# First-batch input load split by row tile, and the last batch's second output projection finished and stored in two halves

A Trainium2 kernel in raw Bass, reviewed for correctness before it was run.

## The reference

~~~python
import numpy as np
import jax
import jax.numpy as jnp
def _softmax(x, axis=-1):
    return jax.nn.softmax(x, axis=axis)
def _gelu(x):
    return jax.nn.gelu(x, approximate=True)
def _silu(x):
    return jax.nn.silu(x)
def _sigmoid(x):
    return jax.nn.sigmoid(x)
def _layernorm(x, axis=-1, eps=1e-05):
    m = jnp.mean(x, axis=axis, keepdims=True)
    v = jnp.var(x, axis=axis, keepdims=True)
    return (x - m) / jnp.sqrt(v + eps)
def _scatter_add(tgt, idx, src, axis=0):
    return tgt.at[idx].add(src)
def _segment_sum(src, seg, n):
    return jax.ops.segment_sum(src, seg, n)
kernel_name = 'mk_recurrent_d1_jaxref_r4_831326'
def setup_inputs(seed: int=0):
    np.random.seed(seed)
    _w = jnp.asarray
    def _L0_attn_setup():
        import jax, jax.numpy as jnp
        import numpy as np
        from math import sqrt
        EMBED_DIM = 256
        NUM_HEADS = 16
        HEAD_DIM = EMBED_DIM // NUM_HEADS
        CAUSAL = True
        key = jax.random.key(seed)
        ks = jax.random.split(key, 5)
        B, S, E = (2, 512, EMBED_DIM)
        x = jax.random.normal(ks[0], (B, S, E), dtype=jnp.float32)
        scale = 1.0 / sqrt(E)
        Wq = jax.random.normal(ks[1], (E, E), dtype=jnp.float32) * scale
        Wk = jax.random.normal(ks[2], (E, E), dtype=jnp.float32) * scale
        Wv = jax.random.normal(ks[3], (E, E), dtype=jnp.float32) * scale
        Wo = jax.random.normal(ks[4], (E, E), dtype=jnp.float32) * scale
        return {'x': x, 'Wq': Wq, 'Wk': Wk, 'Wv': Wv, 'Wo': Wo}
    _L0_attn_in = _L0_attn_setup()
    def _L0_ffn_setup():
        import jax, jax.numpy as jnp
        import numpy as np
        DIM = 256
        HIDDEN = 768
        SCALE = 1.0 / 127.0
        def _dequant(w_int, dtype):
            return w_int.astype(dtype) * jnp.asarray(SCALE, dtype)
        key = jax.random.key(seed)
        k_x, k_g, k_u, k_d = jax.random.split(key, 4)
        x = jax.random.normal(k_x, (4, 512, DIM), dtype=jnp.float32)
        w_gate = jax.random.randint(k_g, (HIDDEN, DIM), -127, 128, dtype=jnp.int32)
        w_up = jax.random.randint(k_u, (HIDDEN, DIM), -127, 128, dtype=jnp.int32)
        w_down = jax.random.randint(k_d, (DIM, HIDDEN), -127, 128, dtype=jnp.int32)
        return {'x': x, 'w_gate': w_gate, 'w_up': w_up, 'w_down': w_down}
    _L0_ffn_in = _L0_ffn_setup()
    _d = {'L0_attn_x': _L0_attn_in['x'], 'L0_attn_Wq': _L0_attn_in['Wq'], 'L0_attn_Wk': _L0_attn_in['Wk'], 'L0_attn_Wv': _L0_attn_in['Wv'], 'L0_attn_Wo': _L0_attn_in['Wo'], 'L0_ffn_w_gate': _L0_ffn_in['w_gate'], 'L0_ffn_w_up': _L0_ffn_in['w_up'], 'L0_ffn_w_down': _L0_ffn_in['w_down']}
    _x0 = _d['L0_attn_x']
    _d['L0_attn_x'] = jax.random.normal(jax.random.fold_in(jax.random.key(seed), 1), (16, 512, 256), dtype=_x0.dtype)
    del _x0
    return _d
def reference(L0_attn_x, L0_attn_Wq, L0_attn_Wk, L0_attn_Wv, L0_attn_Wo, L0_ffn_w_gate, L0_ffn_w_up, L0_ffn_w_down):
    def _L0_attn_ref(x, Wq, Wk, Wv, Wo):
        import jax, jax.numpy as jnp
        import numpy as np
        from math import sqrt
        EMBED_DIM = 256
        NUM_HEADS = 16
        HEAD_DIM = EMBED_DIM // NUM_HEADS
        CAUSAL = True
        B, S, E = x.shape
        H, D = (NUM_HEADS, HEAD_DIM)
        def proj(W):
            y = jnp.einsum('bse,fe->bsf', x, W)
            return y.reshape(B, S, H, D).transpose(0, 2, 1, 3)
        q, k, v = (proj(Wq), proj(Wk), proj(Wv))
        scores = jnp.einsum('bhsd,bhtd->bhst', q, k)
        if CAUSAL:
            mask = jnp.triu(jnp.ones((S, S), dtype=bool), k=1)
            scores = jnp.where(mask, -jnp.inf, scores)
        attn = jax.nn.softmax(scores / sqrt(D), axis=-1)
        out = jnp.einsum('bhst,bhtd->bhsd', attn, v)
        out = out.transpose(0, 2, 1, 3).reshape(B, S, E)
        return jnp.einsum('bse,fe->bsf', out, Wo)
    def _L0_ffn_ref(x, w_gate, w_up, w_down):
        import jax, jax.numpy as jnp
        import numpy as np
        DIM = 256
        HIDDEN = 768
        SCALE = 1.0 / 127.0
        def _dequant(w_int, dtype):
            return w_int.astype(dtype) * jnp.asarray(SCALE, dtype)
        wg = _dequant(w_gate, x.dtype)
        wu = _dequant(w_up, x.dtype)
        wd = _dequant(w_down, x.dtype)
        gate = jnp.einsum('bsd,hd->bsh', x, wg)
        up = jnp.einsum('bsd,hd->bsh', x, wu)
        h = jax.nn.silu(gate) * up
        return jnp.einsum('bsh,dh->bsd', h, wd)
    x = L0_attn_x
    xn = _layernorm(x, axis=-1)
    s = _L0_attn_ref(xn, L0_attn_Wq, L0_attn_Wk, L0_attn_Wv, L0_attn_Wo)
    g = _silu(_L0_ffn_ref(xn, L0_ffn_w_gate, L0_ffn_w_up, L0_ffn_w_down))
    x = x + s * g
    return x
_drawn_inputs = setup_inputs
def setup_inputs(seed=0):
    import zlib
    import numpy as np
    out = dict(_drawn_inputs(seed))
    spreads = {}
    factors = {}
    for name, (base, spread) in spreads.items():
        noise = np.random.default_rng([zlib.crc32(name.encode()), seed]).standard_normal(out[name].shape)
        drawn = base * np.exp(spread * noise) if base else spread * noise
        out[name] = jnp.asarray(drawn.astype(out[name].dtype))
    for name, factor in factors.items():
        out[name] = (out[name] * factor).astype(out[name].dtype)
    return out
~~~

## The kernel before

This version passed the check below.

~~~python
import concourse.bass as bass
from concourse import mybir
from contextlib import ExitStack
FP32, F32R, BF16, INT32 = mybir.dt.float32, mybir.dt.float32r, mybir.dt.bfloat16, mybir.dt.int32
ACT = mybir.ActivationFunctionType
ALU = mybir.AluOpType
AX = mybir.AxisListType
P = 128
B, S, E = 16, 512, 256
H = 16
D = E // H
F = 768
KT = E // P
FT = F // P
TT = S // P
PAIRS = H // 2
HALF = 2 * P
STACK = 64
MROW = 3
VW = D + 1
SCALE_W = 1.0 / 127.0
SCALE_S = 1.0 / D ** 0.5
EPS = 1e-5
MASKED = -3.0e38
COUNT = dict(
    f_tr=2, d_xm=1, f_qk=4, f_v=2, f_gg=FT, f_gu=FT, f_dn=2, f_op=2, f_mt=2, f_sm=22, f_st=20, f_pv=12,
    d_ln=3, d_rs=1, d_rc=2, d_xn=1, d_xh=2, d_xl=2, d_qh=4, d_ql=4, d_v=2, d_t=FT, d_a=FT, d_h=FT,
    d_hh=FT, d_hl=FT, d_t2=2, d_g=2, d_y=2, d_fin=2, d_nmh=2, d_nml=2, d_sm=22, d_ex=20,
    d_mk=20, d_ov=4, d_on=2, d_oh=2, d_ol=2)
MAXIMA = [(i, range(j, j + together)) for first in (0, PAIRS // 2) for i, together in ((0, 4), (1, 2), (2, 1), (3, 1))
          for j in range(first, first + PAIRS // 2, together)]
PIECES = [[(0, 0, 0)], [(1, 0, 0)], [(0, 3, 384), (0, 1, 0)], [(1, 3, 384), (1, 1, 0)], [(0, 2, 0), (1, 2, 256)]]
RELEASED = dict(tr="d_xl", qk="d_ql", v="d_v", gg="d_a", gu="d_h", dn="d_g", op="d_y", mt="d_nml", sm="d_sm", st="d_ex")
RING = 7
SLOTS = 5
SCORES = 20
def table(text):
    units = [u.split() for u in text.split(",")]
    return [(kind, int(ahead), int(k), tuple(int(c) for c in "".join(at))) for kind, ahead, k, *at in units]
HEAD = table("""
    ld 1 0, la 0 0, lb 0 0, wt 0 0, tr 0 0 6, tr 0 1 1, wt 0 1, wt 0 2, qk 0 0 6, wt 0 3, qk 0 1 2, wt 0 4, gg 0 0 1, wt 0 5,
    ls 0 0, gg 0 1 5, gu 0 0 6, ls 0 1, wt 0 6, qk 0 2 2, qk 0 3 5, sm 0 0 34, mk 0 0 34, ls 0 2, sm 0 1 01, mk 0 1 01,
    gu 0 1 6, la 1 0, hs 0 0, sm 0 2 56, xr 0 0, mk 0 2 56, sm 0 3 23, mk 0 3 23, gg 0 2 4, lm 1 0, v 0 0 1, sm 0 4 56,
    mk 0 4 56, sm 0 5 23, mk 0 5 23, sm 0 6 01, sm 0 7 56, mk 0 6 01, mk 0 7 56, sm 0 8 34, sm 0 9 01, mk 0 8 34, mk 0 9 01,
    sm 0 10 34, mk 0 10 34, sm 0 11 56, fl 0 0, ls 0 3, mt 0 0 2, gu 0 2 3, sm 0 12 01, mk 0 11 56, gg 0 3 4, mk 0 12 01,
    v 0 1 2, sm 0 13 34, lt 1 0, hs 0 1, lc 1 0, mk 0 13 34, sm 0 14 56, ld 2 0, mk 0 14 56, hs 0 2, sm 0 15 01, mk 0 15 01,
    gg 0 4 2, st 0 0 56, st 0 1 34, st 0 2 01, fl 0 1, if 0 0, st 0 3 56, sm 0 16 34, mk 0 16 34, gu 0 3 2, sm 0 17 01,
    st 0 4 34, mk 0 17 01, pv 0 0, st 0 5 56, sm 0 18 01, mk 0 18 01, st 0 6 34, pv 0 1, lb 1 0, sm 0 19 56, la 2 0,
    st 0 7 12, mk 0 19 56, dn 0 0 0, gg 0 5 3, gu 0 4 2, st 0 8 56, sm 0 20 01, sm 0 21 34, mk 0 20 01, mk 0 21 34, pv 0 2,
    lx 1 0, lm 2 0, gu 0 5 2, lt 2 0, hs 0 3, pv 0 3, hs 0 4, pv 0 4, mt 0 1 1, qk 1 0 4, st 0 9 01, ls 1 0, qk 1 1 5,
    gg 1 0 2, gu 1 0 0, hs 0 5, gg 1 1 1, v 1 0 5, st 0 10 01, st 0 11 23, qk 1 2 6, st 0 12 01, sm 1 0 23, ls 1 1,
    mk 1 0 23, pv 0 5, sm 1 1 56, mk 1 1 56, gu 1 1 1, sm 1 2 23, mk 1 2 23, ls 1 2, sm 1 3 56, mk 1 3 56, lc 2 0, gg 1 2 4,
    st 0 13 01, sm 1 4 23, mk 1 4 23, pv 0 6, od 0 0, sm 1 5 01, lb 2 0, mk 1 5 01, sm 1 6 56, mk 1 6 56, st 0 14 23,
    qk 1 3 4, st 0 15 23, sm 1 7 01, ls 1 3, mk 1 7 01, dn 0 1 6, hs 1 0, gu 1 2 0, v 1 1 3, or 0 0, sm 1 8 56, mk 1 8 56,
    st 0 16 01, sm 1 9 34, mk 1 9 34, hs 1 1, pv 0 7, sm 1 10 01, hs 1 2, mk 1 10 01, sm 1 11 56, st 0 17 23, mk 1 11 56,
    pv 0 8, mt 1 0 1, gg 1 3 0, st 0 18 34, st 0 19 56, sm 1 12 12, mk 1 12 12, ob 0 0, on 0 0, pv 0 9, sm 1 13 34,
    mk 1 13 34, sm 1 14 12, mk 1 14 12, pv 0 10, sm 1 15 56, st 1 0 34, pv 0 11, mk 1 15 56, st 1 1 12, sm 1 16 34,
    mk 1 16 34, gg 1 4 0, sm 1 17 56, st 1 2 23, od 0 1, gu 1 3 1, os 0 0, gg 1 5 0, st 1 3 23, gu 1 4 4, mk 1 17 56,
    sm 1 18 01, mk 1 18 01, sm 1 19 23, mk 1 19 23, dn 1 0 4, gu 1 5 0, lx 2 0, or 0 1, pv 1 0, st 1 4 45, st 1 5 23,
    sm 1 20 01, zr 0 0, ob 0 1, pv 1 1, mk 1 20 01, st 1 6 56, qk 2 0 4, st 1 7 56, sm 1 21 01, mk 1 21 01, ls 2 0, hs 1 3,
    on 0 1, qk 2 1 3, gg 2 0 5, ls 2 1, mt 1 1 4, pv 1 2, v 2 0 0, st 1 8 23, pv 1 3, st 1 9 56, os 0 1, gu 2 0 4, qk 2 2 3,
    qk 2 3 2, st 1 10 01, sm 2 0 56, st 1 11 34, ls 2 2, mk 2 0 56, pv 1 4, ls 2 3, pv 1 5, od 1 0, st 1 12 56, sm 2 1 23,
    mk 2 1 23, st 1 13 01, sm 2 2 45, mk 2 2 45, hs 1 4, st 1 14 23, sm 2 3 01, mk 2 3 01, pv 1 6, sm 2 4 56, hs 1 5,
    mk 2 4 56, sm 2 5 34, st 1 15 12, mk 2 5 34, pv 1 7, pv 1 8, sm 2 6 01, sm 2 7 56, mk 2 6 01, st 1 16 23, mk 2 7 56,
    or 1 0, op 0 0 4, dn 1 1 1, gg 2 1 2, op 0 1 5, hs 2 0, sm 2 8 34, mk 2 8 34, sm 2 9 01, mk 2 9 01, st 1 17 56, pv 1 9,
    sm 2 10 23, mk 2 10 23, st 1 18 45, xr 1 0, st 1 19 01, gu 2 1 6, mt 2 0 4, sm 2 11 23, mk 2 11 23, sm 2 12 56,
    mk 2 12 56, hs 2 1, gg 2 2 1, sm 2 13 23, mk 2 13 23, v 2 1 4, sm 2 14 01, mk 2 14 01, sm 2 15 56, mk 2 15 56, st 2 0 23,
    pv 1 10""")
PERIOD = table("""
    ld 2 0, on 0 0, zr 0 0, ob 0 0, pv 0 11, sm 1 16 45, lt 2 0, st 1 1 01, la 2 0, st 1 2 23, mk 1 16 45, lm 2 0, gg 1 3 6,
    os 0 0, lc 2 0, gu 1 2 1, gg 1 4 2, st 1 3 34, pv 1 0, st 1 4 56, sm 1 17 01, st 1 5 34, mk 1 17 01, od 0 1, gu 1 3 2,
    sm 1 18 56, mk 1 18 56, hs 1 2, sm 1 19 01, st 1 6 34, mk 1 19 01, lb 2 0, pv 1 1, pv 1 2, sm 1 20 23, mk 1 20 23,
    st 1 7 56, sm 1 21 01, mk 1 21 01, pv 1 3, st 1 8 23, or 0 1, st 1 9 45, ob 0 1, gg 1 5 6, lx 2 0, gu 1 4 0, gu 1 5 3,
    dn 1 0 1, hs 1 3, mt 1 1 5, qk 2 0 2, on 0 1, hs 1 4, gg 2 0 0, qk 2 1 6, gu 2 0 5, hs 1 5, gg 2 1 1, qk 2 2 0, ls 2 0,
    os 0 1, dn 1 1 6, gu 2 1 5, ls 2 1, st 1 10 12, st 1 11 34, pv 1 4, pv 1 5, sm 2 0 01, mk 2 0 01, ls 2 2, sm 2 1 56,
    st 1 12 34, mk 2 1 56, op 0 0 2, sm 2 2 34, sm 2 3 01, mk 2 2 34, mk 2 3 01, qk 2 3 6, ls 2 3, op 0 1 2, hs 2 0,
    sm 2 4 34, st 1 13 01, od 1 0, sm 2 5 56, mk 2 4 34, mk 2 5 56, v 2 0 2, sm 2 6 34, mk 2 6 34, st 1 14 01, sm 2 7 56,
    mk 2 7 56, pv 1 6, sm 2 8 34, mk 2 8 34, st 1 15 12, xr 1 0, sm 2 9 56, mk 2 9 56, pv 1 7, st 1 16 34, sm 2 10 01,
    mk 2 10 01, or 1 0, pv 1 8, sm 2 11 56, st 1 17 23, mk 2 11 56, mt 2 0 0, gg 2 2 1, sm 2 12 34, st 1 18 56, mk 2 12 34,
    hs 2 1, v 2 1 2, st 1 19 01, sm 2 13 56, mk 2 13 56, pv 1 9, sm 2 14 23, mk 2 14 23, sm 2 15 01, st 2 0 56, mk 2 15 01,
    pv 1 10""")
TAIL = table("""
    sm 1 16 23, on 0 0, mk 1 16 23, st 1 1 45, ob 0 0, st 1 2 01, gu 1 2 6, pv 0 11, sm 1 17 45, mk 1 17 45, st 1 3 01,
    od 0 1, sm 1 18 23, mk 1 18 23, pv 1 0, os 0 0, sm 1 19 56, st 1 4 01, mk 1 19 56, st 1 5 34, pv 1 1, st 1 6 12,
    sm 1 20 56, mk 1 20 56, pv 1 2, hs 1 2, sm 1 21 01, mk 1 21 01, st 1 7 45, or 0 1, pv 1 3, mt 1 1 6, st 1 8 01,
    st 1 9 23, dn 1 0 4, gg 1 3 2, ob 0 1, st 1 10 56, pv 1 4, on 0 1, pv 1 5, st 1 11 34, od 1 0, os 0 1, st 1 12 01,
    gu 1 3 2, st 1 13 34, st 1 14 01, pv 1 6, st 1 15 23, st 1 16 01, pv 1 7, or 1 0, st 1 17 45, pv 1 8, st 1 18 12,
    st 1 19 34, ob 1 0, op 0 0 6, pv 1 9, pv 1 10, on 1 0, pv 1 11, od 1 1, op 0 1 1, os 1 0, gg 1 4 6, gg 1 5 3, hs 1 3,
    or 1 1, gu 1 4 3, gu 1 5 4, hs 1 4, hs 1 5, os 1 1, ob 1 1, xr 1 0, on 1 1, zr 0 0, zr 1 0, dn 1 1 4, op 1 0 6, op 1 1 1""")
BRANCH = [kind for kind, *_ in HEAD].index("if")
def build(nc, x, xT, wqT, wkT, wvT, woT, wgT, wuT, wdT, out, scratch_o, scratch_r, scratch_m):
    with ExitStack() as ctx:
        def sb(name, shape, dt=FP32):
            return ctx.enter_context(nc.sbuf_tensor(name, shape, dt))
        def sem(name):
            return ctx.enter_context(nc.semaphore(name))
        W = {w: [sb(f"w{w}_{part}", [P, k, n]) for part in ("hi", "lo")]
             for w, k, n in (("k", KT, E), ("q", KT, E), ("v", KT, E), ("g", KT, F), ("u", KT, F), ("d", FT, E), ("o", KT, E))}
        XR = sb("x_again", [P, TT, E])
        XIN = sb("x_in", [P, TT, E])
        XTR = sb("x_transposed", [P, KT, S])
        ROWS = sb("mean_and_rstd", [P, S, 2])
        STATS = sb("stats", [P, TT, 6])
        MV = sb("mv", [P, TT, 2])
        VAR = sb("var", [P, TT])
        MINUS_HALF = sb("minus_half", [P, TT])
        XT = [sb(f"xt_{part}", [P, KT, S]) for part in ("hi", "lo")]
        QKP = [sb(f"qk_{part}", [P, 2, S]) for part in ("hi", "lo")]
        QS = [sb(f"q_stack{i}", [P, PAIRS, S]) for i in range(2)]
        KS = [sb(f"k_stack{i}", [P, PAIRS, S]) for i in range(2)]
        V = [sb(f"v{i}", [P, TT, H, VW]) for i in range(2)]
        MX = sb("row_max", [P, 2, P])
        NM = [sb(f"neg_max_{part}", [64, P]) for part in ("hi", "lo")]
        PR = sb("probs", [P, SLOTS, 2, 512])
        O = sb("o", [P, S])
        OC = sb("o_compact", [P, S])
        SUMS = sb("sums", [64, 64])
        RSUMS = sb("sum_reciprocals", [64, 64])
        RDEN = sb("o_reciprocals", [P, S])
        OT = [sb(f"o_{part}", [P, KT, S]) for part in ("hi", "lo")]
        T = sb("gated", [P, 3, 2 * HALF])
        HT = [sb(f"h_{part}", [P, FT, HALF]) for part in ("hi", "lo")]
        GATES = sb("gates", [P, 2, TT, E])
        LOW = sb("low_parts", [P, 4])
        LOW1 = sb("low_parts_all", [1, 1])
        FLAG = sb("low_parts_used", [1, 1], INT32)
        IDF = sb("identity", [P, P])
        IDB = sb("half_identities_bf16", [P, 2 * P], BF16)
        MASK = sb("causal_mask", [P, 4, P + 64], BF16)
        ZERO = sb("zeros", [P, 512], BF16)
        PS = ctx.enter_context(nc.psum_tensor("bank", [P, RING, 512], FP32))
        PVB = ctx.enter_context(nc.psum_tensor("values", [P, 512], FP32))
        sems = {name: sem(name) for name in COUNT}
        s_flag = sem("s_flag")
        s_const, s_fixed = sem("s_const"), sem("s_fixed")
        s_w = {w: sem(f"s_w{w}") for w in W}
        c_wf, c_wh, c_wl = sem("c_wf"), sem("c_wh"), sem("c_wl")
        s_xr, s_sum, s_rst, s_xt, s_mr, s_bc = sem("s_xr"), sem("s_sum"), sem("s_rst"), sem("s_xt"), sem("s_mr"), sem("s_bc")
        s_x, s_out, s_zero, s_rows, s_ost = sem("s_x"), sem("s_out"), sem("s_zero"), sem("s_rows"), sem("s_ost")
        s_m = [sem(f"s_m{i}") for i in range(2)]
        s_stack = [sem(f"s_stack{i}") for i in range(4)]
        s_oc = [sem(f"s_oc{i}") for i in range(2)]
        def r(ap):
            return ap.bitcast(F32R)
        def both(banks):
            return PS[:, banks[0]:banks[1] + 1:banks[1] - banks[0], :]
        def nth(name, beta, k):
            return beta * COUNT[name] + k + 1
        def wait(e, s, value):
            if value > 0:
                e.wait_ge(s, value)
        def after(e, name, beta, k):
            wait(e, sems[name], nth(name, beta, k))
        def signal(ins, name):
            ins.then_inc(sems[name], 1)
        def parts_product(dst, lhs, rhs, start, stop, parts=((0, 0), (0, 1), (1, 0))):
            for j, (a, b) in enumerate(parts):
                last = nc.tensor.matmul(dst, r(lhs[a]), r(rhs[b]), start=start and j == 0,
                                        stop=stop and j == len(parts) - 1)
            return last
        def weights_split(e, beta, w):
            if beta == 0:
                wait(e, c_wl, ORDER.index(w) + 1)
        short = [False]
        def u_ld(en, e, beta, par, k, banks, prev):
            if en == "sp":
                if beta == 1:
                    after(e, "f_tr", 0, 1)
                after(e, "d_ln", beta - 1, 0)
                e.dma_start(XIN[:], x[beta].rearrange("(t p) e -> p t e" if beta == 0 else "(p t) e -> p t e", p=P)).then_inc(s_x, 16)
        def u_xr(en, e, beta, par, k, banks, prev):
            if en == "sp":
                wait(e, s_out, 32 * beta)
                e.dma_start(XR[:], x[beta].rearrange("(t p) e -> p t e", p=P)).then_inc(s_xr, 16)
        def u_la(en, e, beta, par, k, banks, prev):
            if en == "dve":
                wait(e, s_x, 16 * (beta + 1))
                for t in range(TT):
                    last = e.bn_stats(STATS[:, t, :], XIN[:, t, :])
                signal(last, "d_ln")
                after(e, "d_ln", beta, 0)
                wait(e, s_mr, 16 * (beta - 1))
                for t in range(TT):
                    last = e.bn_aggr(MV[:, t, :], STATS[:, t, :])
                signal(last, "d_ln")
                after(e, "d_ln", beta, 1)
                signal(e.tensor_scalar_add(VAR[:], MV[:, :, 1], EPS), "d_ln")
            elif en == "pool":
                after(e, "d_ln", beta, 2)
                wait(e, s_mr, 16 * (beta - 1))
                signal(e.tensor_tensor(MV[:, :, 1], VAR[:], MINUS_HALF[:], ALU.pow), "d_rs")
        def u_lm(en, e, beta, par, k, banks, prev):
            if en == "sp":
                after(e, "d_rs", beta, 0)
                e.dma_start(scratch_m.rearrange("(p t) j -> p t j", p=P), MV[:]).then_inc(s_mr, 16)
        def u_lc(en, e, beta, par, k, banks, prev):
            if en == "sp":
                wait(e, s_mr, 16 * beta)
                after(e, "d_xn", beta - 1, 0)
                e.dma_start(ROWS[:], scratch_m.rearrange("(o s) j -> o s j", o=1).to_broadcast([P, S, 2])).then_inc(s_bc, 16)
        def u_lt(en, e, beta, par, k, banks, prev):
            if en == "sp":
                after(e, "d_xl", beta - 1, 1)
                e.dma_start(XTR[:], xT[beta].rearrange("(k p) s -> p k s", p=P)).then_inc(s_xt, 16)
        def u_lb(en, e, beta, par, k, banks, prev):
            if beta == 0 and en == "dve":
                after(e, "d_rs", 0, 0)
                for t in range(TT):
                    last = e.tensor_scalar(XIN[:, t, :], XIN[:, t, :], MV[:, t, 0:1], MV[:, t, 1:2],
                                           ALU.subtract, ALU.mult)
                signal(last, "d_xn")
            elif beta > 0 and en == "pool":
                wait(e, s_xt, 16 * beta)
                wait(e, s_bc, 16 * beta)
                mean, rstd = [ROWS[:, :, j].rearrange("p (o s) -> p o s", o=1).to_broadcast([P, KT, S]) for j in range(2)]
                signal(e.tensor_tensor(XTR[:], XTR[:], mean, ALU.subtract), "d_xm")
                after(e, "d_xm", beta - 1, 0)
                signal(e.tensor_tensor(XTR[:], XTR[:], rstd, ALU.mult), "d_xn")
        def u_lx(en, e, beta, par, k, banks, prev):
            if en == "act":
                after(e, "d_xn", beta, 0)
                for name, last in (("f_qk", 3), ("f_v", 1), ("f_gg", FT - 1), ("f_gu", FT - 1)):
                    after(e, name, beta - 1, last)
                e.activation(r(XT[0][:]).rearrange("p k s -> p (k s)"), XTR[:].rearrange("p k s -> p (k s)"), ACT.Copy)\
                 .then_inc(sems["d_xh"], 2)
            elif en == "dve":
                after(e, "d_xh", beta, 1)
                e.tensor_tensor(r(XT[1][:]), XTR[:], XT[0][:], ALU.subtract).then_inc(sems["d_xl"], 2)
        def u_tr(en, e, beta, par, k, banks, prev):
            if en == "pe":
                after(e, "d_xn", beta, 0)
                prev(e)
                for t in range(TT):
                    last = e.transpose(PS[:, banks[0], t * P:(t + 1) * P], XIN[:, t, k * P:(k + 1) * P], IDF[:])
                signal(last, "f_tr")
            elif en == "act":
                after(e, "f_tr", beta, k)
                signal(e.activation(r(XT[0][:, k, :]), PS[:, banks[0], :], ACT.Copy), "d_xh")
            elif en == "dve":
                after(e, "d_xh", beta, k)
                signal(e.tensor_tensor(r(XT[1][:, k, :]), PS[:, banks[0], :], XT[0][:, k, :], ALU.subtract), "d_xl")
        def u_qk(en, e, beta, par, k, banks, prev):
            w, m = "kqkq"[k], k // 2
            if en == "pe":
                after(e, "d_xl", beta, 1)
                weights_split(e, beta, w)
                prev(e)
                for t in range(KT):
                    last = parts_product(PS[:, banks[0], :], [part[:, t, m * P:(m + 1) * P] for part in W[w]],
                                         [part[:, t, :] for part in XT], t == 0, t == KT - 1)
                signal(last, "f_qk")
            elif en == "act":
                after(e, "f_qk", beta, k)
                wait(e, s_stack[(k + 2) % 4], 48 * (beta + k // 2))
                signal(e.activation(r(QKP[0][:, k % 2, :]), PS[:, banks[0], :], ACT.Copy), "d_qh")
            elif en == "dve":
                after(e, "d_qh", beta, k)
                signal(e.tensor_tensor(r(QKP[1][:, k % 2, :]), PS[:, banks[0], :], QKP[0][:, k % 2, :], ALU.subtract), "d_ql")
        def u_ls(en, e, beta, par, k, banks, prev):
            if en == "sp":
                m = k // 2
                after(e, "d_ql", beta, k)
                half = slice(m * PAIRS // 2, (m + 1) * PAIRS // 2)
                stack, order = ((KS[par], (0, 0, 1)), (QS[par], (0, 1, 0)))[k % 2]
                for n, part in enumerate(order):
                    e.dma_start(stack[n:P:4, half, :], QKP[part][:, k % 2, :]).then_inc(s_stack[k], 16)
        def u_v(en, e, beta, par, k, banks, prev):
            if en == "pe":
                after(e, "d_xl", beta, 1)
                weights_split(e, beta, "v")
                prev(e)
                for j in range(2):
                    t = 2 * k + j
                    for kt in range(KT):
                        last = parts_product(PS[:, banks[0], j * E:(j + 1) * E], [part[:, kt, t * P:(t + 1) * P] for part in XT],
                                             [part[:, kt, :] for part in W["v"]], kt == 0, kt == KT - 1)
                signal(last, "f_v")
            elif en == "act":
                after(e, "f_v", beta, k)
                if beta < 2:
                    e.wait_ge(s_const, 11)
                signal(e.activation(V[par][:, 2 * k:2 * k + 2, :, 0:D].rearrange("p t h d -> p (t h) d"),
                                    PS[:, banks[0], :].rearrange("p (h d) -> p h d", d=D), ACT.Copy), "d_v")
        def gate_or_up(e, w, beta, k, bank):
            half, pair = divmod(k, FT // 2)
            weights_split(e, beta, w)
            for i in range(2):
                f = 2 * pair + i
                for kt in range(KT):
                    last = parts_product(PS[:, bank, i * HALF:(i + 1) * HALF], [part[:, kt, f * P:(f + 1) * P] for part in W[w]],
                                         [part[:, kt, half * HALF:(half + 1) * HALF] for part in XT],
                                         kt == 0, kt == KT - 1, ((0, 0), (0, 1), (1, 0))[:2 if short[0] else 3])
            return last
        def u_gg(en, e, beta, par, k, banks, prev):
            slot = k % 3
            if en == "pe":
                if k == 0:
                    after(e, "d_xl", beta, 1)
                prev(e)
                signal(gate_or_up(e, "g", beta, k, banks[0]), "f_gg")
            elif en == "act":
                after(e, "f_gg", beta, k)
                after(e, "d_hl", beta, k - 3)
                signal(e.activation(T[:, slot, :], PS[:, banks[0], :], ACT.Tanh, scale=0.5 * SCALE_W), "d_t")
            elif en == "dve":
                after(e, "d_t", beta, k)
                signal(e.scalar_tensor_tensor(out=T[:, slot, :], in0=T[:, slot, :], scalar=1.0, in1=PS[:, banks[0], :],
                                              op0=ALU.add, op1=ALU.mult), "d_a")
        def u_gu(en, e, beta, par, k, banks, prev):
            slot = k % 3
            if en == "pe":
                if k == 0:
                    after(e, "d_xl", beta, 1)
                prev(e)
                signal(gate_or_up(e, "u", beta, k, banks[0]), "f_gu")
            elif en == "dve":
                after(e, "f_gu", beta, k)
                after(e, "d_a", beta, k)
                signal(e.scalar_tensor_tensor(out=T[:, slot, :], in0=PS[:, banks[0], :], scalar=0.5 * SCALE_W * SCALE_W,
                                              in1=T[:, slot, :], op0=ALU.mult, op1=ALU.mult), "d_h")
        def u_hs(en, e, beta, par, k, banks, prev):
            f, slot = 2 * (k % (FT // 2)), k % 3
            if en == "act":
                if k == FT // 2:
                    after(e, "f_dn", beta, 0)
                elif k == 0:
                    after(e, "f_dn", beta - 1, 1)
                after(e, "d_h", beta, k)
                signal(e.activation(r(HT[0][:, f:f + 2, :]).rearrange("p f s -> p (f s)"), T[:, slot, :], ACT.Copy), "d_hh")
            elif en == "pool":
                after(e, "d_hh", beta, k)
                signal(e.tensor_tensor(r(HT[1][:, f:f + 2, :]).rearrange("p f s -> p (f s)"), T[:, slot, :],
                                       HT[0][:, f:f + 2, :].rearrange("p f s -> p (f s)"), ALU.subtract), "d_hl")
        def gate(par, k):
            return GATES[:, par, 2 * k:2 * k + 2, :].rearrange("p t e -> p (t e)")
        def u_dn(en, e, beta, par, k, banks, prev):
            if en == "pe":
                after(e, "d_hl", beta, FT // 2 * (k + 1) - 1)
                weights_split(e, beta, "d")
                prev(e)
                for j in range(2):
                    for f in range(FT):
                        last = parts_product(PS[:, banks[0], j * E:(j + 1) * E], [part[:, f, j * P:(j + 1) * P] for part in HT],
                                             [part[:, f, :] for part in W["d"]], f == 0, f == FT - 1,
                                             ((0, 0), (1, 0), (0, 1))[:2 if short[0] else 3])
                signal(last, "f_dn")
            elif en == "act":
                after(e, "f_dn", beta, k)
                after(e, "d_fin", beta - 2, k)
                signal(e.activation(gate(par, k), PS[:, banks[0], :], ACT.Tanh, scale=0.5 * SCALE_W), "d_t2")
            elif en == "dve":
                after(e, "d_t2", beta, k)
                signal(e.scalar_tensor_tensor(out=gate(par, k), in0=gate(par, k), scalar=1.0, in1=PS[:, banks[0], :],
                                              op0=ALU.add, op1=ALU.mult), "d_g")
        def u_sm(en, e, beta, par, k, banks, prev):
            i, pairs = MAXIMA[k]
            keys, half = P * (i + 1), k // (len(MAXIMA) // 2)
            if en == "pe":
                if k % (len(MAXIMA) // 2) == 0:
                    for which in range(2):
                        wait(e, s_stack[2 * half + which], 48 * (beta + 1))
                    if half == 0 and beta < 2:
                        e.wait_ge(s_rows, 64)
                    elif half == 0:
                        wait(e, s_zero, 16 * (beta - 1))
                prev(e)
                for j, pair in enumerate(pairs):
                    for parity, n in enumerate(banks):
                        low = 64 * parity
                        nc.tensor.matmul(PS[:, n, j * keys:(j + 1) * keys],
                                         r(QS[par][low:low + STACK, pair, i * P:(i + 1) * P]),
                                         r(KS[par][low:low + STACK, pair, 0:keys]), start=j == 0, stop=False,
                                         skip_group_check=True)
        def u_mk(en, e, beta, par, k, banks, prev):
            i, pairs = MAXIMA[k]
            keys, n, half = P * (i + 1), len(pairs), k // (len(MAXIMA) // 2)
            if en == "pe":
                for upper in (1, 0):
                    for parity, m in enumerate(banks):
                        low = 64 * parity
                        scores = PS[:, m, 0:n * keys].rearrange("p (n t) -> p n t", n=n)
                        last = nc.tensor.matmul(scores[:, :, i * P + 64 * upper:keys],
                                                IDB[low:low + 64, low + 64 - 64 * upper:low + 192 - 64 * upper],
                                                MASK[low:low + 64, 0:n, low:low + P - 64 * upper], start=False, stop=upper == 0,
                                                skip_group_check=True)
                signal(last, "f_sm")
            elif en == "dve":
                after(e, "f_sm", beta, k)
                if beta == 0:
                    e.wait_ge(s_const, 12)
                at = pairs[0] % (PAIRS // 2)
                rows = MX[:, half, 32 * half:32 * half + 32].rearrange("p (b n i) -> p b n i", b=2, i=TT)[:, :, at:at + n, i]
                scores = both(banks)[:, :, 0:n * keys].rearrange("p b (n t) -> p b n t", n=n)
                signal(e.tensor_reduce(rows, scores, axis=AX.X, op=ALU.max), "d_sm")
        def u_mt(en, e, beta, par, k, banks, prev):
            half = slice(32 * k, 32 * k + 32)
            if en == "pe":
                prev(e, ("sm", len(MAXIMA) // 2 * (k + 1) - 1))
                signal(e.transpose(PS[:, banks[0], 0:P], MX[:, k, :], IDF[:]), "f_mt")
            elif en == "act":
                after(e, "f_mt", beta, k)
                wait(e, s_m[k], 32 * beta)
                signal(e.activation(r(NM[0][half, :]), PS[half, banks[0], 0:P], ACT.Copy, scale=-1.0), "d_nmh")
            elif en == "dve":
                after(e, "d_nmh", beta, k)
                signal(e.scalar_tensor_tensor(out=r(NM[1][half, :]), in0=PS[half, banks[0], 0:P], scalar=-1.0, in1=NM[0][half, :],
                                              op0=ALU.mult, op1=ALU.subtract), "d_nml")
            elif en == "sp":
                after(e, "d_nml", beta, k)
                for part in range(2):
                    e.dma_start(QS[par][MROW + 32 * part:P:64, 4 * k:4 * k + 4, :].rearrange("o a (i s) -> o (a i) s", i=TT),
                                NM[part][half, :]).then_inc(s_m[k], 16)
        def u_zr(en, e, beta, par, k, banks, prev):
            if en == "sp":
                after(e, "f_st", beta, 19)
                e.dma_start(QS[par][MROW:P:32, :, :].rearrange("p a (i s) -> p (a i) s", i=2),
                            ZERO[0:4, :].bitcast(FP32).rearrange("p (o s) -> p o s", o=1).to_broadcast([4, 2 * PAIRS, 256]))\
                 .then_inc(s_zero, 16)
        def u_st(en, e, beta, par, k, banks, prev):
            g, kind = divmod(k, len(PIECES))
            if en == "pe":
                if k % 10 == 0:
                    wait(e, s_m[k // 10], 32 * (beta + 1))
                prev(e)
                for cp, j, at in PIECES[kind]:
                    for parity, n in enumerate(banks):
                        low, pair, w = 64 * parity, 2 * g + cp, S - j * P
                        last = nc.tensor.matmul(PS[:, n, at:at + w], r(KS[par][low:low + STACK, pair, j * P:(j + 1) * P]),
                                                r(QS[par][low:low + STACK, pair, j * P:S]), start=True, stop=True)
                signal(last, "f_st")
            elif en == "act":
                beta_before, k_before = divmod(SCORES * beta + k - SLOTS, SCORES)
                before, kind_before = divmod(k_before, len(PIECES))
                after(e, "f_pv", beta_before, 3 * before + kind_before // 2)
                after(e, "f_st", beta, k)
                signal(e.activation(PR[:, (SCORES * beta + k) % SLOTS, :, :], both(banks), ACT.Exp, scale=SCALE_S), "d_ex")
            elif en == "pool":
                after(e, "d_ex", beta, k)
                for starts in (((0, 2, 512),), ((0, 2, 512),), ((0, 2, 512), (384, 2, 512)),
                               ((0, 2, 512), (384, 2, 512)), ((0, 4, 256),))[kind]:
                    at, many, apart = starts
                    diag = PR[:, (SCORES * beta + k) % SLOTS, :, :].rearrange("p b s -> p (b s)").rearrange("p (m s) -> p m s", s=apart)[:, :, at:at + P]
                    last = e.affine_select(out=diag, in_=diag, compare_op=ALU.is_ge, fill=0.0, base=0,
                                           pattern=[[0, many], [1, P]], channel_multiplier=-1)
                signal(last, "d_mk")
        def u_pv(en, e, beta, par, k, banks, prev):
            g, part = divmod(k, 3)
            if en == "pe":
                if k == 0:
                    after(e, "d_v", beta, 1)
                if part == 0:
                    after(e, "d_ov", beta, g - 1)
                after(e, "d_mk", beta, 5 * g + (1, 3, 4)[part])
                for n in range((1, 2, 1)[part]):
                    for cp in range(2):
                        kind = (cp, 2 + cp, 4)[part]
                        j, at = ((0, 0), ((1, 0), (3, 384))[n], (2, 256 * cp))[part]
                        for parity in range(2):
                            c = 2 * cp + parity
                            last = nc.tensor.matmul(PVB[32 * c:32 * c + VW, j * P:S], V[par][:, j, 4 * g + c, :],
                                                    PR[:, (SCORES * beta + 5 * g + kind) % SLOTS, parity, at:at + S - j * P], start=part == 0, stop=part == 2)
                signal(last, "f_pv")
            elif en == "act" and part == 2:
                wait(e, s_ost, 16 * (4 * beta + g))
                after(e, "f_pv", beta, k)
                signal(e.activation(O[:], PVB[:], ACT.Copy), "d_ov")
            elif en == "sp" and part == 2:
                wait(e, s_oc[g // 2], 32 * beta)
                after(e, "d_ov", beta, g)
                e.dma_start(scratch_o[g * P:(g + 1) * P, :], O[:]).then_inc(s_ost, 16)
        def heads8(k):
            return scratch_o[k * 2 * P:(k + 1) * 2 * P, :].rearrange("(h r) s -> h r s", r=32)
        def u_od(en, e, beta, par, k, banks, prev):
            if en == "sp":
                wait(e, s_ost, 16 * (4 * beta + 2 * (k + 1)))
                after(e, "d_ol", beta, k - 1)
                e.dma_start(SUMS[:], heads8(k)[:, D, :].rearrange("h (a s) -> h a s", s=64)).then_inc(s_sum, 16)
                e.dma_start(OC[:], heads8(k)[:, 0:D, :]).then_inc(s_oc[k], 16)
        def u_or(en, e, beta, par, k, banks, prev):
            if en == "dve":
                wait(e, s_sum, 32 * beta + 16 * (k + 1))
                signal(e.reciprocal(RSUMS[:], SUMS[:]), "d_rc")
            elif en == "sp":
                after(e, "d_rc", beta, k)
                e.dma_start(scratch_r[k].rearrange("h (a s) -> (h a) s", s=64), RSUMS[:]).then_inc(s_rst, 16)
        def u_ob(en, e, beta, par, k, banks, prev):
            if en == "sp":
                wait(e, s_rst, 32 * beta + 16 * (k + 1))
                if beta == 0:
                    e.wait_ge(s_rows, 64)
                e.dma_start(RDEN[:], scratch_r[k].rearrange("h (o s) -> h o s", o=1).to_broadcast([8, D, S])).then_inc(s_oc[k], 16)
        def u_on(en, e, beta, par, k, banks, prev):
            if en == "pool":
                wait(e, s_oc[k], 32 * (beta + 1))
                signal(e.tensor_tensor(OC[:], OC[:], RDEN[:], ALU.mult), "d_on")
        def u_os(en, e, beta, par, k, banks, prev):
            if en == "act":
                if k == 0:
                    after(e, "f_op", beta - 1, 1)
                after(e, "d_on", beta, k)
                signal(e.activation(r(OT[0][:, k, :]), OC[:], ACT.Copy), "d_oh")
            elif en == "dve":
                after(e, "d_oh", beta, k)
                signal(e.tensor_tensor(r(OT[1][:, k, :]), OC[:], OT[0][:, k, :], ALU.subtract), "d_ol")
        def u_op(en, e, beta, par, k, banks, prev):
            if en == "pe":
                after(e, "d_ol", beta, 1)
                prev(e)
                for j in range(2):
                    t = 2 * k + j
                    for kt in range(KT):
                        last = parts_product(PS[:, banks[0], j * E:(j + 1) * E], [part[:, kt, t * P:(t + 1) * P] for part in OT],
                                             [part[:, kt, :] for part in W["o"]], kt == 0, kt == KT - 1)
                signal(last, "f_op")
            elif en == "dve":
                after(e, "d_g", beta, k)
                after(e, "f_op", beta, k)
                signal(e.scalar_tensor_tensor(out=gate(par, k), in0=PS[:, banks[0], :], scalar=0.5 * SCALE_W,
                                              in1=gate(par, k), op0=ALU.mult, op1=ALU.mult), "d_y")
            elif en == "pool":
                after(e, "d_y", beta, k)
                if k == 0:
                    wait(e, s_xr, 16 * (beta + 1))
                rows = XR[:, 2 * k:2 * k + 2, :].rearrange("p t e -> p (t e)")
                signal(e.tensor_tensor(rows, gate(par, k), rows, ALU.add), "d_fin")
            elif en == "sp":
                after(e, "d_fin", beta, k)
                e.dma_start(out[beta].rearrange("(t p) e -> p t e", p=P)[:, 2 * k:2 * k + 2, :],
                            XR[:, 2 * k:2 * k + 2, :]).then_inc(s_out, 16)
        def u_wt(en, e, beta, par, k, banks, prev):
            w, src, stage = WEIGHTS[k]
            if en == "act":
                if src.dtype == FP32:
                    e.wait_ge(s_w[w], 16)
                else:
                    e.wait_ge(c_wf, "gud".index(w) + 1)
                e.activation(r(W[w][0][:]).rearrange("p t n -> p (t n)"), stage, ACT.Copy).then_inc(c_wh, 1)
            elif en == "dve":
                if src.dtype == FP32:
                    e.wait_ge(s_w[w], 16)
                e.wait_ge(c_wh, k + 1)
                e.tensor_tensor(r(W[w][1][:]).rearrange("p t n -> p (t n)"), stage,
                                W[w][0][:].rearrange("p t n -> p (t n)"), ALU.subtract).then_inc(c_wl, 1)
            elif en == "pool" and src.dtype != FP32:
                e.wait_ge(s_w[w], 16)
                e.tensor_copy(stage, stage.bitcast(INT32)).then_inc(c_wf, 1)
        def u_if(en, e, beta, par, k, banks, prev):
            pass
        def u_fl(en, e, beta, par, k, banks, prev):
            if en == "dve" and k == 0:
                e.wait_ge(c_wl, len(W))
                for i, w in enumerate("gud"):
                    e.tensor_reduce(LOW[:, i:i + 1], W[w][1][:].rearrange("p t n -> p (t n)"), axis=AX.X, op=ALU.max,
                                    apply_absolute_value=True).then_inc(s_flag, 1)
                e.wait_ge(s_flag, 3)
                e.tensor_reduce(LOW[:, 3:4], LOW[:, 0:3], axis=AX.X, op=ALU.max).then_inc(s_flag, 1)
            elif en == "dve":
                e.wait_ge(s_flag, 5)
                e.tensor_reduce(LOW1[:], PVB[0:1, 0:P], axis=AX.X, op=ALU.max).then_inc(s_flag, 1)
                e.wait_ge(s_flag, 6)
                e.tensor_scalar(FLAG[:], LOW1[:], 0.0, None, ALU.is_gt).then_inc(s_flag, 1)
            elif en == "pe" and k == 1:
                e.wait_ge(s_flag, 4)
                e.transpose(PVB[0:1, 0:P], LOW[:, 3:4], IDF[:]).then_inc(s_flag, 1)
        UNIT = dict(wt=u_wt, ld=u_ld, xr=u_xr, la=u_la, lm=u_lm, lc=u_lc, lt=u_lt, lb=u_lb, lx=u_lx, tr=u_tr, qk=u_qk, ls=u_ls, v=u_v, gg=u_gg, gu=u_gu, hs=u_hs,
                    fl=u_fl, dn=u_dn, sm=u_sm, mk=u_mk, mt=u_mt, zr=u_zr, st=u_st, pv=u_pv, od=u_od, ob=u_ob, on=u_on, os=u_os, op=u_op)
        UNIT["or"], UNIT["if"] = u_or, u_if
        def step(en, e, b, units, users):
            for kind, ahead, k, banks in units:
                def prev(e, *also, banks=banks, beta=b + ahead):
                    latest = {u[0]: u for u in sorted([users[n] for n in banks if n in users] + [(kind, beta, k) for kind, k in also])}
                    for last, last_beta, last_k in latest.values():
                        after(e, RELEASED[last], last_beta, last_k)
                UNIT[kind](en, e, b + ahead, (b + ahead) % 2, k, banks, prev)
                if kind in RELEASED:
                    users.update((n, (kind, b + ahead, k)) for n in banks)
        stage_p = PR[:].rearrange("p a b c -> p (a b c)")
        stage_g = GATES[:].rearrange("p a t e -> p (a t e)")
        WEIGHTS = [
            ("k", wkT, stage_p[:, 0:512]), ("q", wqT, stage_p[:, 512:1024]), ("g", wgT, stage_p[:, 1024:2560]),
            ("u", wuT, stage_p[:, 2560:4096]), ("v", wvT, stage_g[:, 1536:2048]), ("o", woT, OC[:]), ("d", wdT, stage_g[:, 0:1536])]
        ORDER = [w for w, *_ in WEIGHTS]
        def later_steps(en, e, users):
            step(en, e, 0, HEAD[BRANCH + 1:], users)
            for b in range(1, B - 2):
                step(en, e, b, PERIOD, users)
            step(en, e, B - 2, TAIL, users)
        def run(en, e):
            users = {}
            step(en, e, 0, HEAD[:BRANCH], users)
            if en != "pe":
                later_steps(en, e, users)
                return
            e.wait_ge(s_flag, 7)
            large = e.value_load(FLAG[0:1, 0:1], min_val=0, max_val=1)
            with e.If(large):
                short[0] = False
                later_steps(en, e, dict(users))
            with e.Else():
                short[0] = True
                later_steps(en, e, dict(users))
        block = ctx.enter_context(nc.Block())
        @block.gpsimd
        def _(e):
            e.memset(IDF[:], 0.0).then_inc(s_const, 1)
            e.memset(IDB[:], 0.0).then_inc(s_const, 1)
            e.memset(MASK[:], 0.0).then_inc(s_const, 1)
            e.memset(ZERO[:], 0.0).then_inc(s_const, 1)
            e.memset(MINUS_HALF[:], -0.5).then_inc(s_const, 1)
            e.wait_ge(s_const, 5)
            for m, first, n in ((IDF, 0, P), (IDB, 64, 2 * P)):
                e.affine_select(out=m[:], in_=m[:], compare_op=ALU.not_equal, fill=1.0, base=first,
                                pattern=[[-1, n]], channel_multiplier=1).then_inc(s_const, 1)
            e.affine_select(out=MASK[:], in_=MASK[:], compare_op=ALU.is_ge, fill=MASKED, base=0,
                            pattern=[[0, 4], [-1, P + 64]], channel_multiplier=1).then_inc(s_const, 1)
            e.memset(RDEN[:], 1.0).then_inc(s_const, 1)
            for v in V:
                e.memset(v[:], 1.0).then_inc(s_const, 1)
            e.memset(MX[:], 0.0).then_inc(s_const, 1)
            run("pool", e)
        @block.sync
        def _(e):
            u_ld("sp", e, 0, 0, 0, (), None)
            for w, src, stage in WEIGHTS:
                dst = stage if src.dtype == FP32 else stage.bitcast(INT32)
                e.dma_start(dst.rearrange("p (t n) -> p t n", t=src.shape[0] // P),
                            src.rearrange("(t p) n -> p t n", p=P)).then_inc(s_w[w], 16)
            e.wait_ge(s_const, 9)
            for i in range(2):
                e.dma_start(KS[i][MROW:P:4, :, :], RDEN[0:32, :].rearrange("p (o s) -> p o s", o=1).to_broadcast([32, PAIRS, S]))\
                 .then_inc(s_rows, 16)
                e.dma_start(QS[i][MROW:P:4, :, :].rearrange("p a (i s) -> p (a i) s", i=2),
                            ZERO[0:32, :].bitcast(FP32).rearrange("p (o s) -> p o s", o=1).to_broadcast([32, 2 * PAIRS, 256]))\
                 .then_inc(s_rows, 16)
            run("sp", e)
            e.wait_ge(s_out, 32 * B)
            e.wait_ge(s_zero, 16 * B)
        @block.scalar
        def _(e):
            run("act", e)
        @block.vector
        def _(e):
            run("dve", e)
        @block.tensor
        def _(e):
            e.wait_ge(s_const, 8)
            nc.tensor.matmul(PVB[:], ZERO[:, 0:P], ZERO[:], start=True, stop=True).then_inc(s_fixed, 1)
            run("pe", e)
_IN = [("x", "L0_attn_x"), ("xT", "L0_attn_x"), ("wqT", "L0_attn_Wq"), ("wkT", "L0_attn_Wk"), ("wvT", "L0_attn_Wv"), ("woT", "L0_attn_Wo"),
       ("wgT", "L0_ffn_w_gate"), ("wuT", "L0_ffn_w_up"), ("wdT", "L0_ffn_w_down")]
def kernel(**inputs):
    import numpy as np
    import concourse.bacc as bacc
    from concourse.bass_utils import run_bass_kernel_spmd
    nc = bacc.Bacc("TRN2", target_bir_lowering=False, num_devices=1, dynamic_dma_scratch_size=1024)
    arrays, args = {}, []
    for name, source in _IN:
        a = np.asarray(inputs[source])
        a = a if name == "x" else a.transpose(0, 2, 1) if name == "xT" else a.T
        if name in ("wqT", "wkT"):
            a = a.reshape(E, 2, PAIRS // 2, 2, D).transpose(0, 1, 3, 4, 2).reshape(E, E)
        a = np.ascontiguousarray(a)
        arrays[name] = a
        args.append(nc.dram_tensor(name, a.shape, mybir.dt.from_np(a.dtype), kind="ExternalInput").ap())
    out = nc.dram_tensor("out", [B, S, E], FP32, kind="ExternalOutput").ap()
    scratch_o = nc.dram_tensor("scratch_o", [H * 32, S], FP32).ap()
    scratch_m = nc.dram_tensor("scratch_m", [S, 2], FP32).ap()
    scratch_r = nc.dram_tensor("scratch_r", [KT, 8, S], FP32).ap()
    build(nc, *args, out, scratch_o, scratch_r, scratch_m)
    r = run_bass_kernel_spmd(nc, [arrays], core_ids=[0])
    return r.results[0]["out"]
~~~

## The change

The change shortens both ends of the schedule. At the start, batch 0 of `x` arrives as four row-tile DMAs, each with its own semaphore, so `bn_stats` can begin once the first tile has landed. At the end, the final `op` unit signals after its first 256 columns; VectorE then does the gating and residual add for that tile, and SP stores it, while TensorE computes the second tile. Doing the last add on VectorE also removes a hop through GpSimd.

~~~diff
--- before.py
+++ after.py
@@ -130,9 +130,10 @@
         ZERO = sb("zeros", [P, 512], BF16)
         PS = ctx.enter_context(nc.psum_tensor("bank", [P, RING, 512], FP32))
         PVB = ctx.enter_context(nc.psum_tensor("values", [P, 512], FP32))
         sems = {name: sem(name) for name in COUNT}
-        s_flag = sem("s_flag")
+        s_flag, s_half = sem("s_flag"), sem("s_half")
+        s_first = [sem(f"s_first{t}") for t in range(TT)]
         s_const, s_fixed = sem("s_const"), sem("s_fixed")
         s_w = {w: sem(f"s_w{w}") for w in W}
         c_wf, c_wh, c_wl = sem("c_wf"), sem("c_wh"), sem("c_wl")
         s_xr, s_sum, s_rst, s_xt, s_mr, s_bc = sem("s_xr"), sem("s_sum"), sem("s_rst"), sem("s_xt"), sem("s_mr"), sem("s_bc")
@@ -173,10 +174,13 @@
                 wait(e, s_out, 32 * beta)
                 e.dma_start(XR[:], x[beta].rearrange("(t p) e -> p t e", p=P)).then_inc(s_xr, 16)
         def u_la(en, e, beta, par, k, banks, prev):
             if en == "dve":
-                wait(e, s_x, 16 * (beta + 1))
+                if beta > 0:
+                    wait(e, s_x, 16 * beta)
                 for t in range(TT):
+                    if beta == 0:
+                        e.wait_ge(s_first[t], 16)
                     last = e.bn_stats(STATS[:, t, :], XIN[:, t, :])
                 signal(last, "d_ln")
                 after(e, "d_ln", beta, 0)
                 wait(e, s_mr, 16 * (beta - 1))
@@ -510,9 +514,28 @@
                     t = 2 * k + j
                     for kt in range(KT):
                         last = parts_product(PS[:, banks[0], j * E:(j + 1) * E], [part[:, kt, t * P:(t + 1) * P] for part in OT],
                                              [part[:, kt, :] for part in W["o"]], kt == 0, kt == KT - 1)
+                    if beta == B - 1 and k == 1 and j == 0:
+                        last.then_inc(s_half, 1)
                 signal(last, "f_op")
+            elif beta == B - 1 and k == 1:
+                for j in range(2):
+                    t = 2 + j
+                    if en == "dve":
+                        after(e, "d_g", beta, 1)
+                        if j == 0:
+                            e.wait_ge(s_half, 1)
+                        else:
+                            after(e, "f_op", beta, 1)
+                        wait(e, s_xr, 16 * B)
+                        e.scalar_tensor_tensor(out=GATES[:, par, t, :], in0=PS[:, banks[0], j * E:(j + 1) * E], scalar=0.5 * SCALE_W,
+                                               in1=GATES[:, par, t, :], op0=ALU.mult, op1=ALU.mult).then_inc(s_half, 1)
+                        e.wait_ge(s_half, 2 + 2 * j)
+                        e.tensor_tensor(XR[:, t, :], GATES[:, par, t, :], XR[:, t, :], ALU.add).then_inc(s_half, 1)
+                    elif en == "sp":
+                        e.wait_ge(s_half, 3 + 2 * j)
+                        e.dma_start(out[beta, t * P:(t + 1) * P, :], XR[:, t, :]).then_inc(s_out, 16)
             elif en == "dve":
                 after(e, "d_g", beta, k)
                 after(e, "f_op", beta, k)
                 signal(e.scalar_tensor_tensor(out=gate(par, k), in0=PS[:, banks[0], :], scalar=0.5 * SCALE_W,
@@ -619,9 +642,10 @@
             e.memset(MX[:], 0.0).then_inc(s_const, 1)
             run("pool", e)
         @block.sync
         def _(e):
-            u_ld("sp", e, 0, 0, 0, (), None)
+            for t in range(TT):
+                e.dma_start(XIN[:, t, :], x[0, t * P:(t + 1) * P, :]).then_inc(s_first[t], 16)
             for w, src, stage in WEIGHTS:
                 dst = stage if src.dtype == FP32 else stage.bitcast(INT32)
                 e.dma_start(dst.rearrange("p (t n) -> p t n", t=src.shape[0] // P),
                             src.rearrange("(t p) n -> p t n", p=P)).then_inc(s_w[w], 16)
@@ -632,9 +656,9 @@
                 e.dma_start(QS[i][MROW:P:4, :, :].rearrange("p a (i s) -> p (a i) s", i=2),
                             ZERO[0:32, :].bitcast(FP32).rearrange("p (o s) -> p o s", o=1).to_broadcast([32, 2 * PAIRS, 256]))\
                  .then_inc(s_rows, 16)
             run("sp", e)
-            e.wait_ge(s_out, 32 * B)
+            e.wait_ge(s_out, 32 * B + 16)
             e.wait_ge(s_zero, 16 * B)
         @block.scalar
         def _(e):
             run("act", e)
~~~

## The check

The check is the build for the chip, then a run in the instruction-level simulator with its race detector on. The run must end, and the outputs must be finite and agree with the reference within bounds. The ways it can end:

A. it passes
B. a data race: two accesses to the same memory (SBUF, PSUM or DRAM) that nothing orders, a PSUM bank conflict among them
C. a semaphore race: a wait that different increments can meet, or an increment or clear that is not ordered with a wait and can change what the wait sees
D. deadlock or hang: instructions wait on each other for ever, whether the build finds the cycle, the simulator stops, or the run times out
E. NaN or inf turns up in an output or on the way
F. wrong values: finite, but they differ from the reference by more than the check allows
G. a read of memory that was never written or still holds another tile's data, or an access out of bounds
H. the build refuses the kernel: no space, an operand or instruction that the hardware rules do not allow, or a check of the builder such as low-precision accumulation
I. the chip stops the program with an error

## The review, before the run

**Final `op` unit, PSUM bank (least trusted).** TAIL ends with `op 1 0 6, op 1 1 1`, so the special path is beta 15, k 1, bank 1.
- TensorE writes tile j=0 to `PS[:, 1, 0:256]` with six matmuls. It fires `last.then_inc(s_half, 1)` and goes straight on to six more matmuls into `PS[:, 1, 256:512]`.
- VectorE passes `e.wait_ge(s_half, 1)` and runs `scalar_tensor_tensor` with `in0=PS[:, banks[0], 0:E]`.
- 512 fp32 columns are exactly one 2 KiB bank, and both accesses cover all 128 partitions. The columns are disjoint; the bank and all four quadrants are the same.
- Nothing makes TensorE's j=1 matmuls wait for that read, and nothing makes the j=0 read wait for `f_op`. Only the j=1 read has `after(e, "f_op", beta, 1)`.

The Trainium skill's PSUM page says a TensorE write and a VectorE read of one bank and quadrant must not overlap, even at disjoint columns. It advises guarding by bank rather than by address.

The overlap is also likely in time. After `f_op` for k=0, VectorE spends roughly 0.65 µs on the 512-column instruction of `op 1 0`. TensorE meanwhile spends a similar time on j=0. VectorE therefore reaches its bank 1 read about when the j=1 matmuls start.

The old code waited for `f_op`, after both halves, before any read. Every other PSUM consumer in the kernel does the same: the ACT and DVE readers of one bank are chained (`d_xh`, `d_t`, `d_t2`), and the ACT copy of PVB comes only after part 2. This is the first place where one engine reads a bank that another is still writing.

**Written bits.** The j=1 group opens with `start=True`, which clears bits over the bank but not data. The j=0 group has already stopped, so its values stay intact. The values should be right if the overlap is tolerated.

**`s_half` counts.** TensorE makes it 1. The VectorE multiply makes it 2, waited as `2 + 2*0`, and the add makes it 3. The j=1 multiply makes it 4, waited as `2 + 2*1`, and the add makes it 5. SP waits for 3 and 5. Each increment is ordered after the previous one, so no wait is ambiguous. Both branches of `e.If(large)` contain the TensorE increment, and exactly one branch runs.

**GATES and XR.** `GATES[:, par, 2:4]` is the same region as `gate(par, 1)`, and `d_g` is waited for. XR is guarded by `wait(e, s_xr, 16 * B)`, and 16 loads give 256. GpSimd's k=0 add touches only XR tiles 0 and 1. Each SP store follows its own add.

**Dropped signals.** `d_y` and `d_fin` for beta 15, k 1 are no longer raised. No later unit uses bank 1, and `u_dn` waits for `d_fin` only at beta-2. No wait is stranded.

**`s_out`.** Fifteen batches give 32 each and the last gives 16 + 32, so the total is 528. The closing wait is `32 * B + 16` = 528.

**First load.** The four DMAs use the same `(t p)` layout as before, on separate semaphores. Each `bn_stats` waits for its own tile. The in-place normalisation follows on VectorE after all four waits, and the transposes wait for `d_xn`. `ld 1` still waits for `f_tr` before overwriting XIN.

**`s_x`.** It now counts only batches 1 to 15. The wait is `16 * beta`, and at beta 15 that is 240 = 15 × 16. No other unit waits on `s_x`.

**Build.** Five more semaphores stay below the 256 on the core, of which some are reserved. Operand shapes are [128, 256] throughout, VectorE takes one PSUM input, and no new memory is allocated. Numerics match the old path, with the add moved to VectorE in fp32.

Every count closes. The one suspicion no line closes is the shared bank at the end. It passes only if the detector compares bytes rather than banks.

Chances: A 27, B 65, C 2, D 1, E 1, F 1, G 1, H 1, I 1.
Forecast: B.

## The result

The version failed with a data race.

~~~text
PsumBankConflict: PSUM bank conflict (core 0): DVE READ(bank) and the earlier PE WRITE(bank) both use PSUM bank 1, partitions 0-31, and nothing orders them: the earlier instruction is PE instruction #8010 and engine DVE is only synchronized with PE instructions through #8004. Two engines may not access one 2048-byte PSUM bank within the same 32-partition quadrant at the same time, reads included and whether or not their bytes overlap (here partitions 0-127 on PE and 0-127 on DVE): the bank is one single-ported RAM per partition and the hardware does not arbitrate. On trn2 the NEFF runs to completion and NRT reports TRAINIUM_NC_ERROR_TYPE_PSUM_COLLISION (NRT_EXEC_COMPLETED_WITH_ERR, code 1004), a colliding read can return corrupted data and a colliding Activation or DVE write is mostly dropped; measured for every pairing of a PE write, an Activation read or write and a DVE read or write in one block, clean across quadrants and across banks. Order the two with a semaphore wait, or put them on different banks. (neuron-cc's scheduler fences such pairs, in a pass concourse does not run; Tile serializes the accesses to each PSUM bank.)
Prior Instruction I-27217 :  PE Matmult out=[dt.float32@bank_set+768:[[3584, 128], [1, 256]]] in=[dt.float32r@wo_hi_set+256:[[512, 128], [1, 256]], dt.float32r@o_lo_set+896:[[1024, 128], [1, 128]]] start_tensor_calc=False stop_tensor_calc=True tile_size=(128, 128) tile_position=(0, 0)  update:S[f_op]++1
Current Instruction I-6633 : DVE TensorScalarPtr wait:S[s_xr]>=256 out=[dt.float32@gates_set+1536:[[2048, 128], [1, 256]]] in=[dt.float32@bank_set+512:[[3584, 128], [1, 256]], 0.003937007874015748, dt.float32@gates_set+1536:[[2048, 128], [1, 256]]] op0=AluOpType.mult reverse0=False op1=AluOpType.mult reverse1=False apply_transpose=False is_tensor_scalar_addr=False is_scalar_tensor_tensor=True is_tensor_tensor_scan=False negate_second_output=False  update:S[s_half]++1
~~~

## The repair

A later version passed the same check. Against the failing version:

~~~diff
--- before.py
+++ after.py
@@ -507,18 +507,21 @@
                 after(e, "d_oh", beta, k)
                 signal(e.tensor_tensor(r(OT[1][:, k, :]), OC[:], OT[0][:, k, :], ALU.subtract), "d_ol")
         def u_op(en, e, beta, par, k, banks, prev):
+            halves = beta == B - 1 and k == 1
+            def product(j):
+                return PVB[:, 0:E] if halves and j == 1 else PS[:, banks[0], j * E:(j + 1) * E]
             if en == "pe":
                 after(e, "d_ol", beta, 1)
                 prev(e)
                 for j in range(2):
                     t = 2 * k + j
                     for kt in range(KT):
-                        last = parts_product(PS[:, banks[0], j * E:(j + 1) * E], [part[:, kt, t * P:(t + 1) * P] for part in OT],
+                        last = parts_product(product(j), [part[:, kt, t * P:(t + 1) * P] for part in OT],
                                              [part[:, kt, :] for part in W["o"]], kt == 0, kt == KT - 1)
-                    if beta == B - 1 and k == 1 and j == 0:
+                    if halves and j == 0:
                         last.then_inc(s_half, 1)
                 signal(last, "f_op")
-            elif beta == B - 1 and k == 1:
+            elif halves:
                 for j in range(2):
                     t = 2 + j
                     if en == "dve":
@@ -528,7 +531,7 @@
                         else:
                             after(e, "f_op", beta, 1)
                         wait(e, s_xr, 16 * B)
-                        e.scalar_tensor_tensor(out=GATES[:, par, t, :], in0=PS[:, banks[0], j * E:(j + 1) * E], scalar=0.5 * SCALE_W,
+                        e.scalar_tensor_tensor(out=GATES[:, par, t, :], in0=product(j), scalar=0.5 * SCALE_W,
                                                in1=GATES[:, par, t, :], op0=ALU.mult, op1=ALU.mult).then_inc(s_half, 1)
                         e.wait_ge(s_half, 2 + 2 * j)
                         e.tensor_tensor(XR[:, t, :], GATES[:, par, t, :], XR[:, t, :], ALU.add).then_inc(s_half, 1)
~~~

## Which parts matter

Each of these was run through the same check:

- only the part of the repair at lines 510 to 510 (from `if en == "pe":`) of the failing version: failed with a data race, as before
- the repair without its part at lines 516 to 521 (from `last = parts_product(PS[:, banks[0], j * E:(j + 1) * E], [part[:, kt, `) of the failing version: failed with a data race, as before
- the repair without its part at lines 531 to 531 (from `e.scalar_tensor_tensor(out=GATES[:, par, t, :], in0=PS[:, banks[0], j `) of the failing version: gave wrong values ("output 0 (16, 512, 256): relative error 1.005e-01 (under 2e-2 is asked for); farthest at (15, 429, 187): -445.05023193359375 for 680.8605346679688")

## Why

The fault lies in three places of `u_op` for `beta == B - 1 and k == 1`:
- `last.then_inc(s_half, 1)`, raised after the j=0 half;
- the TensorE destination `PS[:, banks[0], j * E:(j + 1) * E]`, which puts both halves in one bank;
- the VectorE read of that same expression, whose only wait on this unit's matmuls is `e.wait_ge(s_half, 1)`.

TAIL ends with `op 1 1 1`, so the bank is 1. A bank is 512 fp32 columns, so j=0 fills its columns 0-255 and j=1 its columns 256-511.

The tool message fits this exactly. The earlier instruction writes `bank_set+768`, which is 512 + 256: bank 1, j=1. Its stationary operand, `o_lo_set+896`, is 512 + 3·128: kt=1, row tile 3, low part. With `stop_tensor_calc=True` and `update:S[f_op]++1` it is the last matmul of the unit. The later instruction reads `bank_set+512`: bank 1, j=0.

Each half takes KT · 3 = 6 matmuls. The message says VectorE is synchronized through #8004 while the write is #8010, a gap of six. #8004 is therefore the last j=0 matmul, the one that raises `s_half`, and #8005 to #8010 are the j=1 half. VectorE waits for `f_op` only in its j=1 trip, and TensorE waits for nothing between the halves. So all six j=1 matmuls are unordered with the j=0 read. The byte ranges are disjoint, but the rule goes by bank and quadrant.

The repair adds `product(j)`. For this one unit it sends j=1 to `PVB[:, 0:E]`, a different bank. Two uses of `product(j)` are needed, one on each engine:
- **TensorE destination (lines 516 to 521).** Without it TensorE still writes j=1 into bank 1, and the run failed with a data race as before.
- **VectorE source (line 531).** Without it TensorE writes j=1 to PVB while VectorE reads bank 1 columns 256-511. The race is no longer the first failure, but values are wrong. The farthest element is (15, 429, 187), and row 429 lies in tile 3 (384 to 511) of batch 15, which is the j=1 half. By TAIL's order the previous user of bank 1 is `op 0 1 1`, so the stale data is probably batch 14's projection; no run shows that.

The part at line 510 only defines `halves` and `product`. Alone it failed with a data race as before, but the other two need it. Replacing `beta == B - 1 and k == 1` by `halves` changes nothing in itself.

This is a cure. The j=0 read and the j=1 writes now use different banks, and the j=1 read still follows `f_op`. PVB is free by then. TensorE enters the unit after `d_ol`, which follows `d_oh`, `d_on`, `s_oc`, `s_ost` and finally `d_ov`, the ScalarE copy out of PVB. No `pv` follows in TAIL.

Making the j=0 read wait for `f_op` should also remove the race, at the cost of the overlap (not run). The split first load, the `s_x` counts, the `s_out` total and the VectorE residual add have nothing to do with the fault; they are unchanged in the version that passed.

The evidence does not settle whether the two accesses would coincide in time. The tool reports missing order, not a measured overlap.

## On a chip

It can do harm: the Trainium skill's page on PSUM reports that a TensorE write overlapping a VectorE read in one bank and quadrant raises `PSUM_COLLISION`, the run ends with status 1004, and colliding reads mostly return wrong data, even at disjoint columns. For this kernel that can mean wrong values in rows 256 to 383 of the last batch, when the j=0 read overlaps the j=1 matmuls. No chip run of this kernel is shown, so how often they would coincide is open.

## The review in hindsight

The review was right, and the deciding step was to compare banks rather than columns: "The columns are disjoint; the bank and all four quadrants are the same." It then checked both directions of order and found that "Only the j=1 read has `after(e, "f_op", beta, 1)`". The tool message confirms the unit, bank, halves and missing order it named.

One flaw is real but did not matter. "TensorE meanwhile spends a similar time on j=0" is offered as evidence of overlap, yet nothing shown gives the rate of these float32r matmuls. The argument did not need timing: the checker asks only whether something orders the two accesses, and the six j=1 matmuls after the `s_half` increment already answer that.

The remaining doubt, "It passes only if the detector compares bytes rather than banks", is settled by the message's "whether or not their bytes overlap".

## What to carry to other kernels

When a signal is moved earlier so that a consumer can start on half of a PSUM result, check which bank the producer writes next. If it is the bank being read, disjoint columns are no protection: order the accesses with a semaphore or put the halves in different banks. When a half moves to another bank, move producer and consumer together; here, moving only the producer turned the race into wrong values. Show also that the other engines' earlier accesses to the borrowed bank are ordered before the new write.
